# A change to a kernel

A Trainium2 kernel in Tile. Each change is traced through the code before it is run; then its result is given, and at the end why.

## The inputs

The reference program's inputs, by name, type and shape:

~~~text
x: float32 [8, 64, 64, 256]
L0_conv_w_qkv: float32 [256, 512]
L0_conv_b_qkv: float32 [512]
L0_conv_dw_kernel: float32 [3, 3, 256, 1]
L0_conv_dw_bias: float32 [256]
L0_conv_w_out: float32 [256, 256]
L0_conv_b_out: float32 [256]
L1_conv_wf: float32 [256, 32]
L1_conv_bf: float32 [32]
L1_conv_uf: float32 [1, 32]
L1_conv_wg: float32 [256, 32]
L1_conv_bg: float32 [32]
L1_conv_ug: float32 [1, 32]
L1_conv_wh: float32 [256, 32]
L1_conv_bh: float32 [32]
L1_conv_uh: float32 [1, 32]
L1_conv_wv: float32 [32, 256]
L1_conv_bv: float32 [256]
L1_conv_uv: float32 [1, 256]
L1_conv_gamma: float32 [1]
~~~

## The kernel

This version passes the check below. Parts that the changes do not touch are left out, as marked.

~~~python
from collections import defaultdict, deque
from contextlib import ExitStack
from functools import cache, partial
from types import SimpleNamespace
import concourse.bass as bass
import concourse.tile as tile
from concourse import mybir
from concourse._compat import with_exitstack
from concourse.masks import make_identity
F32 = mybir.dt.float32
I32 = mybir.dt.int32
AF = mybir.ActivationFunctionType
ALU = mybir.AluOpType
AX = mybir.AxisListType
P = 128
C = 256
H = W = 64
N = H * W
TB = 512
NB = N // TB
D = 32
NQ = P // D
L2_EPS = 1e-12
SUM_MAX, SUM_MIN = 1e20, 1e-20
# ... lines 25 to 34 stand in the diff
    def __init__(self, pieces, due=0, needs=(), after=(), ready=0, bank=False):
        self.pieces, self.due, self.ready = deque(pieces), due, ready
        self.needs, self.after, self.bank = list(needs), list(after), bank
        self.done, self.end, self.first = False, 0.0, None
    def begin(self):
        return max((n.end for n in self.needs), default=0.0)
    def work(self, engine):
        return sum(d for _, chain in self.pieces for e, d in chain if e == engine)
class Flow:
    def __init__(self):
        self.t = 0
        self.clock = dict(pe=0.0, act=0.0, dve=0.0)
        self.lanes = dict(pe=[], turn=[], act=[], dve=[], sp=[])
        self.open = None
        self.held = None
        self.exp_end = 0.0
    def add(self, lane, *args, **kw):
        task = Task(*args, **kw)
        task.lane = lane
        self.lanes[lane].append(task)
        return task
    def run(self, task):
        fn, chain = task.pieces.popleft()
# ... lines 58 to 84 left out
    def fill_pe(self, late):
        limit = self.exp_end + LAG - DRAIN
        begun = self.clock["pe"]
        while True:
# ... lines 89 to 92 left out
            total, rate = 0.0, 0.0
# ... lines 94 to 97 left out
            for k in sorted(tasks, key=lambda k: (k is not self.open, k.due)):
                chain = dict(k.pieces[0][1])
# ... lines 100 to 119 left out
    def fill_dve(self):
        until = self.clock["pe"]
        while self.clock["dve"] < until:
            now = self.clock["dve"]
            tasks = self.waiting("dve")
            ready = [k for k in tasks if k.begin() <= now + 0.05]
# ... lines 126 to 132 left out
    def step(self, scores, values):
# ... lines 134 to 142 left out
        for task in sorted(self.waiting("turn"), key=lambda k: k.due):
# ... lines 144 to 148 left out
        self.held = values
# ... lines 150 to 154 left out
        for task in self.waiting("sp"):
# ... lines 156 to 161 left out
def part_of(n, terms):
    w = TB // HALVES
    return n % terms, slice(n // terms * w, (n // terms + 1) * w)
def product(nc, out, lhsT, rhs, start=True, stop=True):
    for r in range(lhsT.shape[1] // D):
        nc.tensor.matmul(out[quad(r), :], lhsT=lhsT[:, quad(r)], rhs=rhs, start=start, stop=stop)
# ... lines 168 to 186 left out
):
    nc = tc.nc
    B = xT.shape[0]
    PSUM = bass.MemoryType.PSUM
    const = ctx.enter_context(tc.tile_pool(name="const", bufs=1))
    ps_mm = ctx.enter_context(tc.tile_pool(name="ps_mm", bufs=2, space=PSUM))
    def mm_tile(name):
        return ps_mm.tile([P, TB], F32, tag="mm", name=name)
    ident = const.tile([P, P], F32, name="ident")
    make_identity(nc, ident)
    ones = const.tile([P, P], F32, name="ones")
    nc.gpsimd.memset(ones, 1.0)
    wqkv_sb = const.tile([P, 2, 2 * C], F32, name="wqkv_sb")
    nc.sync.dma_start(out=wqkv_sb, in_=w_qkv.rearrange("(k p) m -> p k m", p=P))
    bqkv_sb = const.tile([P, 4], F32, name="bqkv_sb")
    nc.sync.dma_start(out=bqkv_sb, in_=b_qkv)
    dw_sb = const.tile([P, 2, 9], F32, name="dw_sb")
    nc.scalar.dma_start(out=dw_sb, in_=dw)
    nc.vector.tensor_scalar_mul(dw_sb, dw_sb, 1.0 / 6.0)
    dwb_sb = const.tile([P, 2], F32, name="dwb_sb")
    nc.scalar.dma_start(out=dwb_sb, in_=dw_bias)
    wout_sb = const.tile([P, 2, C], F32, name="wout_sb")
# ... lines 209 to 216 stand in the diff
        prep = prep_ctx.enter_context(tc.tile_pool(name="prep", bufs=2))
        def rows(ap, n, name):
            t = prep.tile([P, n], F32, name=name, bufs=1)
            nc.scalar.dma_start(out=t, in_=ap.to_broadcast([P, n]))
            return t
        u_r = [rows(ufgh[z], D, f"u_r{z}") for z in range(3)]
        uv_r = rows(uv, C, "uv_r")
        gam = rows(gamma, 1, "gam")
        raw = prep.tile([P, 2, 3, D], F32, name="raw", bufs=1)
        for z in range(3):
            nc.scalar.dma_start(
                out=raw[:, :, z, :], in_=wfgh[z].rearrange("(k p) m -> p k m", p=P)
            )
        bout_c = prep.tile([P, 2], F32, name="bout_c", bufs=1)
# ... lines 231 to 237 stand in the diff
            nc.scalar.dma_start(out=wv_raw[quad(r), :], in_=wv)
        def rsqrt_of(total, name):
            t = prep.tile([P, 1], F32, tag="sn_t", name=f"{name}_t")
            nc.vector.tensor_scalar_max(t, total, L2_EPS)
            nc.scalar.activation(t, t, AF.Sqrt)
            r = prep.tile([P, 1], F32, tag="sn_r", name=f"{name}_r")
            nc.vector.reciprocal(r, t)
            return r
        def inv_sigma(name, w3, u_r, kp):
            kc, n = len(w3), w3[0].shape[1]
            prod = prep.tile([P, C], F32, tag="sn_p", name=f"{name}_p")
            pv = prod[:kp, : kc * n].rearrange("p (k n) -> p k n", k=kc)
            for k in range(kc):
                nc.vector.tensor_mul(pv[:, k, :], w3[k], u_r[:kp, :])
            a = prep.tile([P, 2], F32, tag="sn_a", name=f"{name}_a")
            nc.vector.tensor_reduce(a[:kp, :kc], pv, AX.X, ALU.add)
            a2 = prep.tile([P, 2], F32, tag="sn_a2", name=f"{name}_a2")
            nc.vector.tensor_mul(a2[:kp, :kc], a[:kp, :kc], a[:kp, :kc])
            pa = mm_tile(f"{name}_pa")
            nc.tensor.matmul(
                pa[:, :kc], lhsT=ones[:kp, :], rhs=a2[:kp, :kc], start=True, stop=True
            )
            ss = prep.tile([P, 1], F32, tag="sn_s", name=f"{name}_s")
            nc.vector.tensor_reduce(ss, pa[:, :kc], AX.X, ALU.add)
            ra = rsqrt_of(ss, f"{name}_a")
            va = prep.tile([P, 2], F32, tag="sn_v", name=f"{name}_v")
            nc.vector.tensor_scalar_mul(va[:kp, :kc], a[:kp, :kc], ra[:kp])
            vb = prep.tile([P, 2, P], F32, tag="sn_vb", name=f"{name}_vb")
            for k in range(kc):
                nc.vector.tensor_scalar_mul(vb[:kp, k, :], ones[:kp, :], va[:kp, k : k + 1])
            pb = mm_tile(f"{name}_pb")
            for k in range(kc):
                nc.tensor.matmul(
                    pb[:, :n], lhsT=vb[:kp, k, :], rhs=w3[k], start=(k == 0), stop=(k == kc - 1)
                )
            bs = prep.tile([P, C], F32, tag="sn_b", name=f"{name}_b")
            nc.vector.tensor_copy(bs[:, :n], pb[:, :n])
            nc.vector.tensor_mul(prod[:, :n], bs[:, :n], bs[:, :n])
            nc.vector.tensor_reduce(ss, prod[:, :n], AX.X, ALU.add)
            rb = rsqrt_of(ss, f"{name}_b")
            nc.vector.tensor_scalar_mul(prod[:, :n], bs[:, :n], rb)
            nc.vector.tensor_mul(prod[:, :n], prod[:, :n], bs[:, :n])
            sg = prep.tile([P, 1], F32, tag="sn_g", name=f"{name}_g")
            nc.vector.tensor_reduce(sg, prod[:, :n], AX.X, ALU.add)
            inv = prep.tile([P, 1], F32, tag="sn_i", name=f"{name}_i")
            nc.vector.reciprocal(inv, sg)
            return inv
        for z in range(3):
            inv = inv_sigma("fgh"[z], [raw[:, k, z, :] for k in range(2)], u_r[z], P)
            nc.vector.tensor_scalar_mul(raw[:, :, z, :], raw[:, :, z, :], inv)
        fgh = raw.rearrange("p k z d -> p k (z d)")
        woutT = prep.tile([P, 2, C], F32, name="woutT", bufs=1)
        for k in range(2):
            pt = mm_tile(f"wt_{k}")
            for m in range(2):
                nc.tensor.transpose(
                    pt[:, m * P : (m + 1) * P], wout_sb[:, m, k * P : (k + 1) * P], ident
                )
            nc.vector.tensor_copy(woutT[:, k, :], pt[:, :C])
        for m in range(2):
            pw = mm_tile(f"wc_{m}")
            for k in range(2):
                nc.tensor.matmul(
                    pw[:, : 3 * D],
                    lhsT=woutT[:, k, m * P : (m + 1) * P],
                    rhs=fgh[:, k, :],
                    start=(k == 0),
                    stop=(k == 1),
# ... lines 306 to 326 stand in the diff
        pools = ExitStack()
        sfx = "e" if exact else ""
        out_bufs = 1 if exact else 2
        state = pools.enter_context(tc.tile_pool(name=f"state{sfx}", bufs=1))
        xpool = pools.enter_context(tc.tile_pool(name=f"xpool{sfx}", bufs=2))
        work = pools.enter_context(tc.tile_pool(name=f"work{sfx}", bufs=2))
        dram = pools.enter_context(
            tc.tile_pool(name=f"dram{sfx}", bufs=2, space=bass.MemoryType.DRAM)
        )
        ptp = pools.enter_context(tc.tile_pool(name=f"ptp{sfx}", bufs=3))
        ps_sc = pools.enter_context(tc.tile_pool(name=f"ps_sc{sfx}", bufs=1, space=PSUM))
        ps_av = pools.enter_context(tc.tile_pool(name=f"ps_av{sfx}", bufs=1, space=PSUM))
# ... lines 339 to 345 stand in the diff
        def sc_tile(name):
            return all_scores
        def weights_of(sc, name, scale):
            pt = ptp.tile([P, NQ, TB], F32, tag="pt", name=name)
            nc.scalar.activation(pt, sc, AF.Exp, scale=scale)
            return pt
        def reciprocals(pz, rt, name):
            zt = work.tile([P, TB], F32, tag="zt", name=f"zt_{name}", bufs=1)
            nc.vector.transpose(zt, pz)
            z = zt.rearrange("p (b j) -> p b j", j=D)[:, :, 0]
            nc.vector.reciprocal(rt, z)
            rr = work.tile([P, TB], F32, tag="rr", name=f"rr_{name}", bufs=1)
            nc.vector.transpose(
                rr.rearrange("p (b j) -> p b j", j=D),
                rt.unsqueeze(2).to_broadcast([P, TB // D, D]),
            )
            return rr
        def negated_rows(negm, name):
            pm = mm_tile(f"pm_{name}")
            for r in range(NQ):
                for c in range(4):
                    nc.tensor.matmul(
                        pm[r * D : r * D + 1, c * P : (c + 1) * P],
                        lhsT=negm[:, c, r : r + 1],
                        rhs=ident,
                        start=True,
                        stop=True,
                    )
            nm = work.tile([P, TB], F32, tag="nm", name=f"nm_{name}", bufs=1)
            for r in range(NQ):
                row = slice(r * D, r * D + 1)
                nc.vector.tensor_copy(nm[row, :], pm[row, :])
            return nm
        def image(b):
# ... lines 380 to 386 stand in the diff
            def load(i):
                xt[i] = xpool.tile([P, 2, TB], F32, tag="x", name=f"x_{b}_{i}")
                nc.sync.dma_start(out=xt[i], in_=load_x(b, i))
            def project(i, m, n):
                if n == 0:
                    part[i, m] = mm_tile(f"pq_{b}_{i}_{m}")
                pq = part[i, m]
                k, cols = part_of(n, 2)
                product(
                    nc, pq[:, cols], wqkv_sb[:, k, m * P : (m + 1) * P], xt[i][:, k, cols],
                    k == 0, k == 1,
                )
                if n < 2 * HALVES - 1:
                    return
                bias = bqkv_sb[:, m : m + 1]
                if m == 0:
                    qh[i] = work.tile([P, TB], F32, tag="qh", name=f"qh_{b}_{i}")
                    nc.scalar.activation(qh[i], pq, AF.Identity, bias=bias)
                elif m == 1:
                    for wq in range(2):
                        nc.scalar.activation(
# ... lines 408 to 414 left out
                            bias=bias,
# ... lines 416 to 419 left out
                else:
                    kn[i] = work.tile([P, TB], F32, tag="kn", name=f"kn_{b}_{i}", bufs=1)
                    nc.scalar.activation(kn[i], pq, AF.Identity, bias=bias)
                    nc.scalar.activation(
# ... lines 424 to 426 left out
                        bias=bias,
                    )
            def swish(i, half):
# ... lines 430 to 432 left out
                v = state.tile(
                    [P, 10, W + 2], F32, tag=f"hv{half}", name=f"hv_{b}_{i}_{half}",
                    bufs=HV[half],
# ... lines 436 to 465 left out
            def values(kind, i):
                k = sources(kind, i)[1]
                pt = mm_tile(f"pv_{b}_{kind}_{i}")
                for c in range(4):
                    cols = slice(c * P, (c + 1) * P)
                    product(nc, pt[:, cols], k[:, cols], ident)
                vs[kind, i] = work.tile([P, 4, P], F32, tag="vs", name=f"vs_{b}_{kind}_{i}")
                nc.scalar.copy(vs[kind, i], pt.rearrange("p (c d) -> p c d", c=4))
            def window_unit(kind, i):
                nm = f"{b}_{'hv'[kind]}{i}"
                u = {}
                def maxima():
                    q, k = sources(kind, i)
                    negm = work.tile([P, 4, NQ], F32, tag="negm", name=f"negm_{nm}")
                    for c in range(4):
                        sc = sc_tile(f"sm_{nm}_{c}")
                        for r in range(NQ):
                            nc.tensor.matmul(
                                sc[:, r, :], lhsT=q[quad(r), c * P : (c + 1) * P],
                                rhs=k[quad(r), :], start=True, stop=True,
                            )
                        nc.vector.tensor_reduce(negm[:, c, :], sc, AX.X, ALU.max, negate=True)
                    u["nm"] = negated_rows(negm, nm)
                def scores(c):
# ... lines 490 to 492 left out
                    sc = sc_tile(f"s_{nm}_{c}")
# ... lines 494 to 505 left out
                def weighted(c):
                    if c == 0:
                        u["num"] = ps_av.tile([P, TB], F32, tag="num", name=f"num_{nm}")
# ... lines 509 to 513 left out
                def add():
                    u["acc"] = work.tile([P, NQ, TB], F32, tag="acc", name=f"acc_{nm}", bufs=1)
                    nc.vector.tensor_add(u["acc"], u.pop(0), u.pop(1))
                def sums(z):
                    if z == "acc":
                        u["sum"] = ps_av.tile([P, TB], F32, tag="sum", name=f"sum_{nm}")
# ... lines 520 to 525 left out
                def release():
                    u["num_sb"] = work.tile(
                        [P, TB], F32, tag="nums" if kind else "ctxh", name=f"nums_{nm}"
                    )
                    nc.scalar.copy(u["num_sb"], u["num"])
                def norm():
                    num = u["num_sb"]
                    rr = reciprocals(u["sum"], recs()[:, kind * NB + i, :], nm)
                    nc.vector.tensor_mul(num, num, rr)
                    u["ctx"] = num
                    if kind:
                        u["ctx"] = work.tile([P, NQ, P], F32, tag="shuf", name=f"shuf_{nm}")
                        via = dram.tile([P, NQ, P], F32, tag="via", name=f"via_{nm}")
                        nc.sync.dma_start(out=via, in_=num.rearrange("p (j c) -> p j c", j=4))
                        for j in range(4):
                            nc.sync.dma_start(
                                out=u["ctx"][quad(j), :, :],
                                in_=via.rearrange("(r d) j c -> d j r c", d=D)[:, j],
# ... lines 544 to 629 stand in the diff
                        maxima()
# ... lines 631 to 638 stand in the diff
                            nc.tensor.matmul(
                                sc[:, r, :], lhsT=ones[row, :], rhs=u["nm"][row, :],
                                start=False, stop=True,
                            )
                    u[c] = weights_of(sc, f"p_{nm}_{c}", 1.0)
                def weighted(c):
                    if c == 0:
# ... lines 646 to 653 stand in the diff
                        u["acc"] = work.tile([P, NQ, TB], F32, tag="acc", name=f"acc_{nm}", bufs=1)
                        nc.vector.tensor_add(u["acc"], u.pop(0), u.pop(1))
                    else:
                        nc.vector.tensor_add(u["acc"], u["acc"], u.pop(c))
# ... lines 658 to 702 stand in the diff
        units, t = [], 0
        def place(u, kind):
            nonlocal t
            u.t, u.kind = t, kind
            units.append(u)
            t += u.steps
        place(ims[0].h[0], "h")
        for n, im in enumerate(ims):
            for u in im.h[1:]:
                place(u, "h")
            for u in im.v:
                place(u, "v")
            if n + 1 < len(ims):
                place(ims[n + 1].h[0], "h")
            elif exact:
                place(
                    SimpleNamespace(steps=12, scores=lambda c: None, weighted=lambda c: None), ""
                )
# ... lines 721 to 727 stand in the diff
            task = Task([])
            task.done, task.step = True, t
            weights[t] = task
            return task
        weights = {}
        for u in units:
            if not u.kind:
                continue
            e = u.t + u.steps
# ... lines 737 to 743 stand in the diff
                    )
                    if c == 1:
                        in_turn("acc", task)
# ... lines 747 to 760 stand in the diff
                )
                in_turn("acc", acc)
                sums = []
                for z, need, due in (("acc", acc, 4), (2, w[2], 5), (3, w[3], 6)):
                    sums.append(
                        flow.add(
                            "pe", [(partial(u.sums, z), [("pe", PROD)])], u.t + due,
                            [need], sums[-1:], ready=u.t + due - 1,
                        )
                    )
                in_turn("sum", sums[0])
                last_users["acc"].append(sums[0])
                for c, task in ((0, acc), (1, acc), (2, sums[1]), (3, sums[2])):
                    readers[u.t + c].append(task)
                total = sums[2]
            u.released = flow.add("act", [(u.release, [("act", COPY)])], e, ready=e)
            shuffle = [("dma", SHUFFLE)] if u.kind == "v" else []
# ... lines 778 to 795 left out
        def product_pieces(f, n, *end):
            pieces = [(partial(f, k), [("pe", PROD / HALVES)]) for k in range(n * HALVES)]
            pieces[-1] = (pieces[-1][0], [("pe", PROD / HALVES), *end])
            return pieces
        for n, im in enumerate(ims):
            last = ims[n - 1] if n else None
            h, v, l = im.h, im.v, im.l
            near, far, sw, cv, pv = {}, {}, {}, {}, {}
            im.near, im.far = near, far
            for i in range(NB):
                u = h[i]
                after = [sw[i - 2, 0], pv[0, i - 2]] if i > 1 else []
                ready = h[i - 1].t if i else max(0, u.t - 4)
                for m in (0, 2):
                    near[i, m] = flow.add(
                        "pe", product_pieces(partial(im.project, i, m), 2, ("act", EVICT)),
                        u.t - 1, [], after, ready, True,
                    )
                pv[0, i] = flow.add(
                    "pe", [(partial(im.values, 0, i), [("pe", PROD), ("act", COPY)])], u.t,
                    [near[i, 2]], [], max(0, u.t - 3), True,
# ... lines 817 to 830 stand in the diff
                        [cv[i - HV[half], half]] if i >= HV[half] else [],
                    )
                    for k in [i - 1] * (i > 0) + [i] * (i == NB - 1):
                        due = (h[k].t if not half else v[k].t) + 8
                        tap = flow.add(
                            "act", [(partial(im.conv, k, half, (0,)), [("act", EVICT)])],
                            due - 5, [sw[k, half], sw[i, half]],
                            last.results[k] if last else [],
                        )
                        taps = [
                            (partial(im.conv, k, half, (q,)), [("dve", TAP)]) for q in range(1, 9)
                        ]
                        cv[k, half] = flow.add("dve", taps, due, [tap])
            for i in range(NB):
                pv[1, i] = flow.add(
                    "pe", [(partial(im.values, 1, i), [("pe", PROD), ("act", COPY)])], v[i].t,
                    [far[k, 3] for k in range(NB)], [], v[i].t - 3, True,
                )
            context = {}
            for kind, us in enumerate((h, v)):
                for i, u in enumerate(us):
                    context[kind, i] = flow.add(
# ... lines 853 to 889 stand in the diff
            if u.kind == "v":
                two_behind("shuf", u.normed, *u.shuffled)
        for n, im in enumerate(ims):
            for i in range(1 if n else 0, NB):
                more = [] if n else [im.far[i, 1], im.far[i, 3]]
                load(im, i, im.near[i, 0], im.near[i, 2], *more)
            if n + 1 < len(ims):
                nxt = ims[n + 1]
                load(nxt, 0, nxt.near[0, 0], nxt.near[0, 2])
                for i in range(NB):
                    load(nxt, i, nxt.far[i, 1], nxt.far[i, 3])
        def unit_scores(u, c):
            if u.kind:
                flow.require(*u.ahead.get(c, ()), *readers.pop(u.t + c - 3, ()))
            u.scores(c)
            if u.kind:
# ... lines 906 to 912 left out
        with tc.manual_schedule():
            last = None
            for u in units:
                for c in range(u.steps):
                    flow.step(partial(unit_scores, u, c), partial(unit_values, u, c, last))
                last = u
            flow.drain()
# ... lines 920 to 922 left out
    attention(
# ... lines 924 to 926 left out
        exact=False,
    )
    check = ctx.enter_context(tc.tile_pool(name="check", bufs=1))
# ... lines 930 to 936 left out
    total = check.tile([1, 1], F32, name="total")
# ... lines 938 to 941 left out
    with tc.If(fine < 2 * P):
        with tc.For_i(0, B) as b:
            attention(
# ... lines 945 to 948 left out
                lambda b, m: out[bass.ds(b * C + m * P, P), :],
                exact=True,
            )
def kernel(**inputs):
    import numpy as np
    import concourse.bacc as bacc
    from concourse.bass_utils import run_bass_kernel_spmd
    a = {k.split("_", 2)[-1] if k != "x" else k: np.asarray(v) for k, v in inputs.items()}
    B = a["x"].shape[0]
    def columns(v, n):
        return v.reshape(n, P).T
    laid = {
        "xT": a["x"].reshape(B, N, C).transpose(0, 2, 1),
        "w_qkv": a["w_qkv"],
        "b_qkv": columns(a["b_qkv"], 4),
        "dw": a["dw_kernel"].reshape(9, 2, P).transpose(2, 1, 0),
        "dw_bias": columns(a["dw_bias"], 2),
# ... lines 966 to 972 stand in the diff
        "uv": a["uv"],
        "gamma": a["gamma"].reshape(1, 1),
    }
    nc = bacc.Bacc("TRN2", target_bir_lowering=False, num_devices=1)
    arrays, args = {}, []
    for name, v in laid.items():
        v = np.ascontiguousarray(v)
        arrays[f"in_{name}"] = v
        args.append(
            nc.dram_tensor(f"in_{name}", v.shape, mybir.dt.from_np(v.dtype), kind="ExternalInput").ap()
        )
    args.append(nc.dram_tensor("out_0", (B * C, N), F32, kind="ExternalOutput").ap())
# ... lines 985 to 987 left out
    out = np.asarray(r.results[0]["out_0"]).reshape(B, C, N)
    return np.ascontiguousarray(out.transpose(0, 2, 1)).reshape(B, H, W, C)
~~~

## The check

Each version is built for the chip and then run in the instruction-level simulator with its race detector on. The run must end, and the outputs must be finite and agree with the reference within bounds. A version can fail by a data race, a semaphore race, a deadlock, NaN or inf, wrong values, a read of memory that it has not written, or a refusal by the build. The simulator fills memory that was never written with NaN and refuses most reads of bytes that still belong to an earlier tile. Tile gives a tile its slot at its first write; tiles of one tag take their slots in the order in which the code first writes them, while other ready work may be reordered; a deadlock over slots is found when the kernel is built.

## Change 1, to the kernel above

~~~diff
--- before.py
+++ after.py
@@ -25,10 +25,10 @@
 def quad(r):
     return slice(r * D, (r + 1) * D)
 HALVES = 2
-HV = (3, 6)
-SCORES, VALUES, PROD, TURN, DRAIN = 0.96, 0.88, 0.86, 0.4, 0.11
+HV = (3, 5)
+SCORES, VALUES, PROD, TURN, DRAIN = 0.96, 0.88, 0.86, 0.65, 0.11
 EXP, EVICT, COPY, VIEW = 1.8, 0.62, 0.52, 0.42
-ADD, FOLD, NORM, SWISH, TAP, CONTEXT = 2.36, 1.9, 2.5, 1.15, 0.77, 1.85
+ADD, NORM, SWISH, TAP, CONTEXT = 2.36, 2.5, 1.15, 0.77, 1.85
 PE_LAG, LAG = 0.28, 0.1
 SHUFFLE, LOAD, HALO = 8.0, 4.5, 2.6
 class Task:
@@ -209,8 +209,9 @@
     nc.scalar.dma_start(out=wout_sb, in_=w_out.rearrange("(k p) m -> p k m", p=P))
     nc.vector.tensor_scalar_mul(wout_sb, wout_sb, 1.0 / 6.0)
     wcomb = const.tile([P, 2, 3 * D], F32, name="wcomb")
-    bcomb = const.tile([3 * D, 1], F32, name="bcomb")
-    wv_sb = const.tile([P, C], F32, name="wv_sb")
+    bcomb = const.tile([P, 2], F32, name="bcomb")
+    wv_sb = const.tile([P, NQ, C], F32, name="wv_sb")
+    nc.gpsimd.memset(wv_sb, 0.0)
     bias_o = const.tile([P, 2], F32, name="bias_o")
     def second_layer_weights():
         prep_ctx = ExitStack()
@@ -231,7 +232,7 @@
         nc.scalar.dma_start(out=bout_c, in_=b_out)
         bv_c = prep.tile([P, 2], F32, name="bv_c", bufs=1)
         nc.scalar.dma_start(out=bv_c, in_=bv)
-        b_raw = prep.tile([3 * D, 1], F32, name="b_raw", bufs=1)
+        b_raw = prep.tile([P, 2], F32, name="b_raw", bufs=1)
         nc.scalar.dma_start(out=b_raw, in_=bfgh)
         wv_raw = prep.tile([P, C], F32, name="wv_raw", bufs=1)
         for r in range(NQ):
@@ -306,21 +307,27 @@
                 )
             nc.vector.tensor_copy(wcomb[:, m, :], pw[:, : 3 * D])
         pb = mm_tile("bc")
-        for k in range(2):
-            nc.tensor.matmul(
-                pb[: 3 * D, 0:1],
-                lhsT=fgh[:, k, :],
-                rhs=bout_c[:, k : k + 1],
-                start=(k == 0),
-                stop=(k == 1),
+        for z, names in enumerate(((0, 1, 0, 1), (2, 2, 2, 2))):
+            for r, name in enumerate(names):
+                for k in range(2):
+                    nc.tensor.matmul(
+                        pb[quad(r), z : z + 1],
+                        lhsT=fgh[:, k, quad(name)],
+                        rhs=bout_c[:, k : k + 1],
+                        start=(k == 0),
+                        stop=(k == 1),
+                    )
+        nc.vector.tensor_add(bcomb, pb[:, 0:2], b_raw)
+        inv = inv_sigma("v", [wv_raw[:D, :]], uv_r, D)
+        for r in range(NQ):
+            nc.vector.tensor_scalar(
+                wv_sb[quad(r), r, :], wv_raw[quad(r), :], inv[quad(r)], gam[quad(r)],
+                ALU.mult, ALU.mult,
             )
-        nc.vector.tensor_add(bcomb, pb[: 3 * D, 0:1], b_raw)
-        inv = inv_sigma("v", [wv_raw[:D, :]], uv_r, D)
-        nc.vector.tensor_scalar(wv_sb, wv_raw, inv, gam, ALU.mult, ALU.mult)
         nc.vector.scalar_tensor_tensor(bias_o, bv_c, gam, bout_c, ALU.mult, ALU.add)
         prep_ctx.close()
     second_layer_weights()
-    seen = [const.tile([P, 3 * NB, TB // D], F32, name=f"seen{i}") for i in range(2)]
+    seen = [const.tile([P, 2 * NB + 2, TB // D], F32, name=f"seen{i}") for i in range(2)]
     for t in seen:
         nc.gpsimd.memset(t, 1.0)
     def attention(images, load_x, out_rows, exact):
@@ -339,7 +346,7 @@
         qv = state.tile([P, NB, TB], F32, name="qv")
         kv = state.tile([P, NB, TB], F32, name="kv")
         act = [state.tile([P, 2, TB], F32, name=f"act{i}") for i in range(NB)]
-        f4 = state.tile([P, NB, P], F32, name="f4")
+        f4 = state.tile([P, N], F32, name="f4")
         gq = state.tile([P, 2, TB], F32, name="gq")
         h_sb = state.tile([P, N // P, D], F32, name="h_sb")
         all_scores = ps_sc.tile([P, NQ, TB], F32, name="s_all")
@@ -380,7 +387,9 @@
             hv, qh, kh, kn, xt, vs, part = {}, {}, {}, {}, {}, {}, {}
             @cache
             def recs():
-                return work.tile([P, 3 * NB, TB // D], F32, tag="recs", name=f"recs_{b}")
+                return work.tile(
+                    [P, 2 * NB + 2, TB // D], F32, tag="recs", name=f"recs_{b}", bufs=out_bufs
+                )
             def note():
                 for t, op in zip(seen, (ALU.max, ALU.min)):
                     nc.vector.tensor_tensor(t, t, recs(), op)
@@ -544,86 +553,84 @@
                             )
                 def context():
                     a = act[i][:, kind, :]
-                    t = work.tile([P, TB], F32, tag="tmp", name=f"tmp_{nm}", bufs=1)
                     if kind:
-                        def view(ap):
-                            return ap.rearrange("p (s h m) -> p h s m", s=8, h=4)
-                        nc.vector.tensor_tensor(
-                            view(t),
-                            u["ctx"].rearrange("p h (s m) -> p h s m", s=8),
-                            view(a),
-                            ALU.add,
-                        )
+                        av = a.rearrange("p (s h m) -> p h s m", s=8, h=4)
+                        ctx = u["ctx"].rearrange("p h (s m) -> p h s m", s=8)
                     else:
-                        nc.vector.tensor_add(t, u["ctx"], a)
+                        av, ctx = a, u["ctx"]
+                    nc.vector.tensor_tensor(av, ctx, av, ALU.add)
                     r = work.tile([P, TB], F32, tag="relu", name=f"ct_{nm}")
-                    nc.vector.tensor_scalar(r, t, 3.0, 0.0, ALU.add, ALU.max)
-                    nc.vector.scalar_tensor_tensor(a, r, 6.0, t, ALU.min, ALU.mult)
+                    nc.vector.tensor_scalar(r, a, 3.0, 0.0, ALU.add, ALU.max)
+                    nc.vector.scalar_tensor_tensor(a, r, 6.0, a, ALU.min, ALU.mult)
                 return SimpleNamespace(
                     steps=4, scores=scores, weighted=weighted, add=add, sums=sums,
                     release=release, norm=norm, context=context,
                 )
-            def next_layer(i):
-                st = {}
-                def project_fgh(n):
-                    if n == 0:
-                        st["pf"] = mm_tile(f"pf_{b}_{i}")
-                    pf = st["pf"]
-                    k, cols = part_of(n, 2)
-                    product(
-                        nc, pf[:, cols], wcomb[:, k, :], act[i][:, k, cols], k == 0, k == 1
-                    )
-                    if n < 2 * HALVES - 1:
-                        return
-                    t = work.tile([P, TB], F32, tag="fgh", name=f"fgh_{b}_{i}", bufs=1)
-                    st["t"] = t
-                    nc.scalar.activation(t[: 3 * D, :], pf[: 3 * D, :], AF.Identity, bias=bcomb)
+            def fgh_tile(name):
+                return work.tile([P, TB], F32, tag="fgh", name=f"{name}_{b}")
+            def project_fg(p, n):
+                if n == 0:
+                    part["fg", p] = mm_tile(f"pf_{b}_{p}")
+                pf = part["fg", p]
+                k, cols = part_of(n, 2)
+                for r in range(NQ):
+                    nc.tensor.matmul(
+                        pf[quad(r), cols],
+                        lhsT=wcomb[:, k, quad(r % 2)],
+                        rhs=act[2 * p + r // 2][:, k, cols],
+                        start=(k == 0), stop=(k == 1),
+                    )
+                if n < 2 * HALVES - 1:
+                    return
+                t = fgh_tile(f"fg{p}")
+                nc.scalar.activation(t, pf, AF.Identity, bias=bcomb[:, 0:1])
+                for i in (2 * p, 2 * p + 1):
+                    z = i % 2 * 2
                     for r in range(NQ):
-                        nc.sync.dma_start(
-                            out=f4[quad(r), i, :], in_=t[quad(0), r * P : (r + 1) * P]
-                        )
-                    nc.sync.dma_start(out=gq[quad(i % NQ), i // NQ, :], in_=t[quad(1), :])
-                def turn_h():
-                    ph = mm_tile(f"ph_{b}_{i}")
+                        nc.sync.dma_start(out=f4[quad(r), i * TB : (i + 1) * TB], in_=t[quad(z)])
+                    nc.sync.dma_start(out=gq[quad(i % NQ), i // NQ, :], in_=t[quad(z + 1)])
+            def project_h(z, n):
+                if n == 0:
+                    part["h", z] = mm_tile(f"phd_{b}_{z}")
+                pf = part["h", z]
+                k, cols = part_of(n, 2)
+                for r in range(NQ):
+                    nc.tensor.matmul(
+                        pf[quad(r), cols],
+                        lhsT=wcomb[:, k, quad(2)],
+                        rhs=act[z * NQ + r][:, k, cols],
+                        start=(k == 0), stop=(k == 1),
+                    )
+                if n == 2 * HALVES - 1:
+                    part["ht", z] = fgh_tile(f"h{z}")
+                    nc.scalar.activation(part["ht", z], pf, AF.Identity, bias=bcomb[:, 1:2])
+            def turn_h(z):
+                ph = mm_tile(f"ph_{b}_{z}")
+                for c in range(4):
+                    cols = slice(c * P, (c + 1) * P)
+                    nc.tensor.transpose(ph[:, cols], part["ht", z][:, cols], ident)
+                nc.vector.tensor_copy(
+                    h_sb[:, z * 16 : (z + 1) * 16, :].rearrange("p (r c) d -> p c r d", c=4),
+                    ph.rearrange("p (c r d) -> p c r d", c=4, d=D),
+                )
+            def global_unit(z):
+                nm = f"{b}_l{z}"
+                u = {}
+                def maxima():
+                    m = work.tile([P, 4, NQ, NB], F32, tag="max", name=f"max_{nm}", bufs=1)
                     for c in range(4):
-                        nc.tensor.transpose(
-                            ph[:, c * D : (c + 1) * D],
-                            st["t"][quad(2), c * P : (c + 1) * P],
-                            ident[quad(2), quad(2)],
-                        )
-                    nc.vector.tensor_copy(
-                        h_sb[:, i * 4 : (i + 1) * 4, :],
-                        ph[:, : 4 * D].rearrange("p (c d) -> p c d", d=D),
-                    )
-                return project_fgh, turn_h
-            def global_unit(j):
-                nm = f"{b}_l{j}"
-                u = {}
-                def queries():
-                    u["g"] = work.tile([P, TB], F32, tag="g4", name=f"g4_{nm}")
-                    for r in range(NQ):
-                        nc.sync.dma_start(
-                            out=u["g"][quad(r), :], in_=gq[quad(j % NQ), j // NQ, :]
-                        )
-                def maxima():
-                    m = work.tile([P, 4, 2, NQ], F32, tag="max", name=f"max_{nm}")
-                    for c in range(4):
-                        for z in range(2):
-                            sc = sc_tile(f"sm_{nm}_{c}_{z}")
+                        for i in range(NB):
+                            sc = sc_tile(f"sm_{nm}_{c}_{i}")
                             for r in range(NQ):
                                 nc.tensor.matmul(
                                     sc[:, r, :],
-                                    lhsT=u["g"][quad(r), c * P : (c + 1) * P],
-                                    rhs=f4[quad(r), z * 4 : (z + 1) * 4, :],
+                                    lhsT=gq[quad(r), z, c * P : (c + 1) * P],
+                                    rhs=f4[quad(r), i * TB : (i + 1) * TB],
                                     start=True, stop=True,
                                 )
-                            nc.vector.tensor_reduce(m[:, c, z, :], sc, AX.X, ALU.max)
-                    one = work.tile([P, 4], F32, tag="max1", name=f"max1_{nm}")
-                    nc.vector.tensor_reduce(
-                        one, m.rearrange("p c z r -> p c (z r)"), AX.X, ALU.max, negate=True
-                    )
+                            nc.vector.tensor_reduce(m[:, c, :, i], sc, AX.X, ALU.max)
                     negm = work.tile([P, 4, NQ], F32, tag="negm", name=f"negm_{nm}")
-                    nc.vector.tensor_copy(negm, one.unsqueeze(2).to_broadcast([P, 4, NQ]))
+                    nc.vector.tensor_reduce(negm, m, AX.X, ALU.max, negate=True)
                     u["nm"] = negated_rows(negm, nm)
                 def scores(c):
                     if exact and c == 0:
@@ -631,8 +638,8 @@
                     sc = sc_tile(f"s_{nm}_{c}")
                     for r in range(NQ):
                         nc.tensor.matmul(
-                            sc[:, r, :], lhsT=f4[quad(r), c, :], rhs=u["g"][quad(r), :],
-                            start=True, stop=not exact,
+                            sc[:, r, :], lhsT=f4[quad(r), c * P : (c + 1) * P],
+                            rhs=gq[quad(r), z, :], start=True, stop=not exact,
                         )
                         if exact:
                             row = slice(r * D, r * D + 1)
@@ -646,8 +653,8 @@
                         u["num"] = ps_av.tile([P, TB], F32, tag="num", name=f"num_{nm}")
                     for r in range(NQ):
                         nc.tensor.matmul(
-                            u["num"][quad(r), :], lhsT=h_sb[:, c * 4 + r, :], rhs=u[c][:, r, :],
-                            start=(c == 0), stop=(c == NB - 1),
+                            u["num"][quad(r), :], lhsT=h_sb[:, c, :], rhs=u[c][:, r, :],
+                            start=(c == 0), stop=(c == 4 * NB - 1),
                         )
                 def add(c):
                     if c == 1:
@@ -658,45 +665,46 @@
                 def release():
                     u["num_sb"] = work.tile([P, TB], F32, tag="nums", name=f"nums_{nm}")
                     nc.scalar.copy(u["num_sb"], u["num"])
-                def fold():
-                    acc = u.pop("acc")
-                    nc.vector.tensor_add(acc[:, 0:2, :], acc[:, 0:2, :], acc[:, 2:4, :])
-                    u["total"] = work.tile([P, TB], F32, tag="total", name=f"total_{nm}", bufs=1)
-                    nc.vector.tensor_add(u["total"], acc[:, 0, :], acc[:, 1, :])
                 def sums():
                     u["sum"] = ps_av.tile([P, TB], F32, tag="sum", name=f"sum_{nm}")
-                    product(nc, u["sum"], ones, u["total"])
+                    for r in range(NQ):
+                        nc.tensor.matmul(
+                            u["sum"][quad(r), :], lhsT=ones[:, :D], rhs=u["acc"][:, r, :],
+                            start=True, stop=True,
+                        )
                 def norm():
-                    rr = reciprocals(u["sum"], recs()[:, 2 * NB + j, :], nm)
+                    rr = reciprocals(u["sum"], recs()[:, 2 * NB + z, :], nm)
                     nc.vector.tensor_mul(u["num_sb"], u["num_sb"], rr)
-                    if j == NB - 1 and not exact:
+                    if z and not exact:
                         note()
-                def result(m, n):
+                def result(r, m, n):
+                    j = z * NQ + r
                     if n == 0:
-                        u["po"] = mm_tile(f"po_{nm}_{m}")
-                    po = u["po"]
+                        part["o", j, m] = mm_tile(f"po_{nm}_{r}_{m}")
+                    po = part["o", j, m]
                     rows = slice(m * P, (m + 1) * P)
                     k, cols = part_of(n, 3)
                     product(
                         nc,
                         po[:, cols],
-                        wv_sb[:, rows] if k == 2 else wout_sb[:, k, rows],
+                        wv_sb[:, r, rows] if k == 2 else wout_sb[:, k, rows],
                         u["num_sb"][:, cols] if k == 2 else act[j][:, k, cols],
                         k == 0,
                         k == 2,
                     )
                     if n == 3 * HALVES - 1:
-                        ot = work.tile([P, TB], F32, tag="ot", name=f"ot_{nm}_{m}", bufs=out_bufs)
+                        ot = work.tile([P, TB], F32, tag="ot", name=f"ot_{nm}_{r}_{m}", bufs=out_bufs)
                         nc.scalar.activation(ot, po, AF.Identity, bias=bias_o[:, m : m + 1])
                         nc.sync.dma_start(out=out_rows(b, m)[:, j * TB : (j + 1) * TB], in_=ot)
                 return SimpleNamespace(
-                    steps=NB, queries=queries, scores=scores, weighted=weighted, add=add,
-                    release=release, fold=fold, sums=sums, norm=norm, result=result,
+                    steps=4 * NB, scores=scores, weighted=weighted, add=add,
+                    release=release, sums=sums, norm=norm, result=result,
                 )
             return SimpleNamespace(
                 load=load, project=project, swish=swish, conv=conv, values=values,
-                next_layer=next_layer, h=[window_unit(0, i) for i in range(NB)],
-                v=[window_unit(1, i) for i in range(NB)], l=[global_unit(j) for j in range(NB)],
+                project_fg=project_fg, project_h=project_h, turn_h=turn_h,
+                h=[window_unit(0, i) for i in range(NB)],
+                v=[window_unit(1, i) for i in range(NB)], l=[global_unit(z) for z in range(2)],
             )
         flow = Flow()
         ims = [image(b) for b in images]
@@ -721,7 +729,7 @@
             for u in im.l:
                 place(u, "l")
         readers = defaultdict(list)
-        last_users = dict(acc=[], sum=[], total=[])
+        last_users = dict(acc=[], sum=[])
         def in_turn(tag, task):
             task.after += last_users[tag][-1:]
         def weights_ready(t):
@@ -737,7 +745,7 @@
             w = [weights_ready(u.t + c) for c in range(u.steps)]
             if u.kind == "l":
                 chain = None
-                for c in range(1, NB):
+                for c in range(1, u.steps):
                     task = flow.add(
                         "dve", [(partial(u.add, c), [("dve", ADD)])], u.t + c + 1,
                         [w[c]] + ([w[0]] if c == 1 else [chain]), ready=u.t + c + 1,
@@ -747,14 +755,11 @@
                         readers[u.t].append(task)
                     readers[u.t + c].append(task)
                     chain = task
-                fold = flow.add("dve", [(u.fold, [("dve", FOLD)])], e, [chain], ready=e)
-                in_turn("total", fold)
-                last_users["acc"].append(fold)
                 total = flow.add(
-                    "pe", [(u.sums, [("pe", PROD)])], e + 2, [fold], ready=e
+                    "pe", [(u.sums, [("pe", PROD)])], e + 2, [chain], ready=e
                 )
                 in_turn("sum", total)
-                last_users["total"].append(total)
+                last_users["acc"].append(total)
             else:
                 acc = flow.add(
                     "dve", [(u.add, [("dve", ADD)])], u.t + 2, w[:2], ready=u.t + 2
@@ -817,14 +822,14 @@
                 )
                 for m in (1, 3):
                     after = [sw[i - 1, 1]] if m == 3 and i else []
-                    ready, due = (last.l[i].t, last.l[i].t + 9) if last else (0, u.t + 1)
+                    ready, due = (last.l[0].t + 8 * i, last.l[0].t + 8 * i + 9) if last else (0, u.t + 1)
                     end = (("act", 2 * (VIEW if m == 1 else EVICT)),)
                     far[i, m] = flow.add(
                         "pe", product_pieces(partial(im.project, i, m), 2, *end), due,
                         [], after, ready, True,
                     )
                 for half in range(2):
-                    due = u.t + 2 if not half else (last.l[i].t + 10) if last else u.t + 6
+                    due = u.t + 2 if not half else (last.l[0].t + 8 * i + 10) if last else u.t + 6
                     sw[i, half] = flow.add(
                         "dve", [(partial(im.swish, i, half), [("dve", SWISH), ("dma", HALO)])],
                         due, [far[i, 3] if half else near[i, 2]],
@@ -853,37 +858,51 @@
                         "dve", [(u.context, [("dve", CONTEXT)])], u.t + (12 if kind else 10),
                         [cv[i, kind], u.normed],
                     )
-            pf, turned, im.results = {}, {}, {}
-            for i in range(NB):
-                project_fgh, turn_h = im.next_layer(i)
-                pf[i] = flow.add(
-                    "pe", product_pieces(project_fgh, 2, ("act", EVICT)),
-                    min(v[i].t + 15, l[0].t + i - 2), [context[0, i], context[1, i]],
-                    [turned[i - 1]] if i else [], 0, True,
-                )
-                turned[i] = flow.add(
-                    "turn", [(turn_h, [("pe", TURN), ("dve", 0.3)])], l[0].t + i, [pf[i]]
-                )
-            for j, u in enumerate(l):
-                u.asked = flow.add(
-                    "sp", [(u.queries, [("dma", 4.0)])], l[j - 1].t + 2 if j else u.t - 4,
-                    [pf[j]], ready=l[j - 1].t + 1 if j else 0,
-                )
-                im.results[j] = [
-                    flow.add(
-                        "pe", product_pieces(partial(u.result, m), 3, ("act", EVICT)),
-                        u.t + u.steps + 9, [u.normed], [], 0, True,
-                    )
-                    for m in range(2)
-                ]
+            pf, ph, turned, im.results = {}, {}, {}, {}
+            order = []
+            for kind, k in (("f", 0), ("f", 1), ("h", 0), ("f", 2), ("f", 3), ("h", 1)):
+                after = order[-1:]
+                if kind == "f":
+                    due = l[0].t + (max(0, 8 * k - 4) if k > 1 else -2)
+                    pf[k] = flow.add(
+                        "pe", product_pieces(partial(im.project_fg, k), 2, ("act", EVICT), ("dma", 4.0)),
+                        due, [context[z, i] for z in range(2) for i in (2 * k, 2 * k + 1)],
+                        [*after, *([turned[0]] if k == 3 else [])], 0, True,
+                    )
+                    order.append(pf[k])
+                else:
+                    due = l[0].t + 16 * k - 1
+                    ph[k] = flow.add(
+                        "pe", product_pieces(partial(im.project_h, k), 2, ("act", EVICT)),
+                        due, [context[z, i] for z in range(2) for i in range(4 * k, 4 * k + 4)],
+                        after, 0, True,
+                    )
+                    order.append(ph[k])
+                    turned[k] = flow.add(
+                        "turn", [(partial(im.turn_h, k), [("pe", TURN), ("dve", TAP)])], due + 1, [ph[k]]
+                    )
+            for z, u in enumerate(l):
+                for r in range(NQ):
+                    im.results[z * NQ + r] = [
+                        flow.add(
+                            "pe", product_pieces(partial(u.result, r, m), 3, ("act", EVICT)),
+                            u.t + u.steps + 6 + (4 if z else 6) * r + 2 * m, [u.normed], [], 0, True,
+                        )
+                        for m in range(2)
+                    ]
             for i in range(NB):
                 h[i].ahead = {0: [near[i, 0], near[i, 2]]}
                 v[i].ahead = {0: [*far.values()]}
-                l[i].ahead = {c: [pf[c], turned[c]] for c in range(NB)}
-                l[i].ahead[0] = [*l[i].ahead[0], l[i].asked]
-                h[i].values, v[i].values, l[i].values = [pv[0, i]], [pv[1, i]], []
+                h[i].values, v[i].values = [pv[0, i]], [pv[1, i]]
                 h[i].used, v[i].used = [context[0, i]], [v[i].normed]
-                l[i].used, v[i].shuffled = im.results[i], [context[1, i]]
+                v[i].shuffled = [context[1, i]]
+            l[0].ahead = {0: [pf[0], pf[1], turned[0]], 16: [pf[2], turned[1]], 24: [pf[3]]}
+            l[1].ahead = {}
+            for z, u in enumerate(l):
+                u.values = []
+                u.used = [k for r in range(NQ) for k in im.results[z * NQ + r]]
+            if exact:
+                l[0].ahead = {0: [*order, *turned.values()]}
         for k, u in enumerate(units):
             if u.kind:
                 two_behind("ctxh" if u.kind == "h" else "nums", u.released, *u.used)
@@ -966,7 +985,9 @@
         "w_out": a["w_out"],
         "b_out": columns(a["b_out"], 2),
         "wfgh": np.stack([a["wf"], a["wg"], a["wh"]]),
-        "bfgh": np.concatenate([a["bf"], a["bg"], a["bh"]]).reshape(3 * D, 1),
+        "bfgh": np.stack(
+            [np.concatenate([a[k] for k in ks]) for ks in (["bf", "bg"] * 2, ["bh"] * NQ)], axis=1
+        ),
         "ufgh": np.stack([a["uf"], a["ug"], a["uh"]]),
         "wv": a["wv"],
         "bv": columns(a["bv"], 2),
~~~

### Trace

**1. The diff, hunk by hunk.**
- Constants: `HV` (3,6) to (3,5) shrinks tag `hv1`; `FOLD` goes; `TURN` is a scheduling cost.
- Weights: `bcomb` is [128,2], `wv_sb` [128,4,256] with a GpSimd memset, `b_raw` [128,2], plus the host layout of `bfgh`.
- Prep: 16 small matmuls into tile `bc`, and four quadrant `tensor_scalar` writes.
- `seen` and `recs` have 18 rows instead of 24; `recs` gets `bufs=out_bufs`.
- `f4` is [128,4096].
- `context` runs in place and tag `tmp` goes.
- `next_layer` becomes `project_fg`, `project_h`, `turn_h`; tag `fgh` gets two slots.
- `global_unit`: two units of 32 steps; tags `g4`, `max1` and `total` go, and `max` has one slot.
- Schedule: new tasks, `ahead`, `used`, `last_users` and due times.

**2. Bias prep.** For z=0 the names are f,g,f,g; for z=1 all are h. Each `pb[quad(r), z:z+1]` is a closed pair k=0, k=1. When z=1 starts in quadrant r, does it destroy column 0? The Trainium skill's PSUM page says `first_mm` clears bits, not data, and group z=0 is already closed, so column 0 stands. All 128 rows of both columns are written before `tensor_add(bcomb, pb[:, 0:2], b_raw)`. Host: four 32-vectors concatenated, then stacked on axis 1, give (128,2) in the same f,g,f,g / h order, for 1-D biases. One PSUM input, one SBUF input: legal.

**3. `wv_sb`.** The memset zeroes 4×256 columns, then `wv_sb[quad(r), r, :]` gets wv·inv·gam. `inv[quad(r)]` and `gam[quad(r)]` start in the quadrant of `wv_raw[quad(r)]`. `inv` has 128 rows, since `vb` spans 128 output columns. The memset and the writes overlap and are tracked. In `result`, `wv_sb[:, r, rows]` is zero outside quadrant r, so the product takes only `num_sb` quadrant r. The other rows are multiplied by zero, harmless if finite; step 6 checks that.

**4. `project_fg` and its DMAs.** p=0: quadrants 0,1 are f,g of `act[0]`, quadrants 2,3 f,g of `act[1]`. p=3: `act[6]`, `act[7]`. Copies: i=2p gives z=0, i=2p+1 gives z=2; `t[quad(z)]` is f and `t[quad(z + 1)]` is g. Shapes [32,512] match on both sides, and dim 0 alone carries partitions. `f4` columns i·512.. are filled in all four quadrants; `gq[quad(i % 4), i // 4]` holds g of tile i.

**5. `project_h`, `turn_h`.** Quadrant r of `part["ht", z]` is h of tile 4z+r. The transpose of column block c puts element (r,d) at `ph[:, c*128 + r*32 + d]`. The destination view `"p (r c) d -> p c r d"` addresses row 16z+4r+c, the key chunk 4·(4z+r)+c. Check: tile 5, chunk 2 is z=1, r=1, row 22 = 5·4+2. It closes. The transposes fill one 2 KiB bank exactly.

**6. The global unit.** Step c: `f4[quad(r), c*P:(c+1)*P]` against `gq[quad(r), z, :]`; each r has its own bank of `all_scores`, so the four row tiles do not share a bank. `weighted(c)` uses `h_sb[:, c, :]`, the same chunk, start at c=0 and stop at c=31, into four column tiles of one bank with K=128. `acc` adds 32 tiles; `sums` reduces `acc[:, r, :]` over 128 keys into quadrant r. `reciprocals` takes column 0 of each 32×32 block after the transpose, a separate value per quadrant, as needed. All rows of `num_sb` are therefore finite. `j = z*NQ + r` matches the query tile.

**7. Exact maxima.** `m[:, c, :, i]` is [128,4], written for c 0..3 and i 0..7, 32 writes that cover the tile. The final reduction over i gives [128,4,4]. `negated_rows` puts `negm[:, c, r]` in row 32r, and scores r adds row 32r. Per-query maxima are correct. l[1] overwrites `nm` only after l[0]'s scores(31).

**8. Readiness.** l[0] step 0 requires pf[0], pf[1] (chunks 0–15, `gq` z=0) and turned[0] (rows 0–15). Step 16 requires pf[2] (16–23) and turned[1]; step 24 requires pf[3]. l[1] needs nothing more, as `gq` z=1 comes from pf[2], pf[3]. Exact requires everything at step 0, before `maxima`.

**9. `fgh` slots.** Order fg0, fg1, h0, fg2, fg3, h1, forced by `after = order[-1:]`. h0 reuses fg0, whose DMA reads were issued inside its own piece. fg3 reuses h0: is turn_h(0) traced first? `[turned[0]] if k == 3` says so. The next image's fg1 reuses h1; turned[1] was forced at step 16. No open reader remains.

**10. `acc`, `sum`, `pt`.** With `fold` gone, `last_users["acc"].append(total)` names the last reader of `acc`. l[1]'s first add comes after l[0].total, which needs only the chain and the previous `sum` user; no cycle. Each `pt` slot: `readers.pop(u.t + c - 3)` forces the add or `sums` task that reads the tile of step c-3, and `weighted` of that step ran two steps earlier.

**11. `HV[1]` = 5 and the longer units.** sw[5,1] follows cv[0,1], which follows the previous image's results[0], available once l[0] is normed. far[7,3] follows sw[6,1], then cv[1,1], then results[1]. The load of near[1] queues behind the far loads. All this is demanded at h[1] or later, after l[1]. sw[7,0] follows cv[4,0] and results[4], which needs l[1].normed; no l step depends on it. The ring does not close on itself.

**12. `act` and `recs`.** `context` reads and writes the same elements with the same view, so in-place use is elementwise. The next image's conv waits for `last.results[k]`. `recs` rows 0..17 are written before `note`: row 16 by l[0].norm, row 17 just before. The next h[0] writes the other slot; exact has one image per body and no `note`.

**13. Space.** Growth: f4 12288, wv_sb 3072, fgh 2048, max 256, together 17664. The main savings: tmp 2048, g4 4096, total 2048, hv1 2640, seen 768, recs 768, together 12368; the small `max1` goes too. Net is about +5296 bytes. The visible fast-mode sum, before slots are rounded up to 32 bytes: const 14448; state 16384+16384+32768+16384+4096+4096+7920+13200 = 111232; xpool 8192; ptp 24576; work 49408 without `kh`. Total 207856. If `kh` has two slots, 211952 against about 208 KiB. The declarations of `kh` and of any temporary in `swish` are left out, so the sum cannot be finished; nothing printed exceeds the limit.

**14. Cost chains.** `("act", EVICT), ("dma", 4.0)` adds dma to a PE chain; swish already uses a dma link on another lane. `run` is left out.

**15. Weighing.** Values, slots and ordering close on printed lines. The riskiest new access is fg3 taking h0's `fgh` slot, closed by `[turned[0]] if k == 3`. The remaining doubt is the tight SBUF total, a possible build refusal. The forecast is a pass.

Verdict before the run: it passes the check (chance of passing: 75 in 100).

### Result

The version passed the check.

## Why change 1 passed

A near version deadlocked:

~~~text
DeadlockException: Deadlock detected!
Tile recs_1_3004 (needed by I-3007, InstReciprocal from kernel.py::363) is waiting for a slot of tag 'recs' of pool 'work' (bufs=1); all of that tag's slots are held by recs_0_674.
Tile p_0_l0_5_3087 (needed by I-3088, InstActivation from kernel.py::357) is waiting for a slot of tag 'pt' of pool 'ptp' (bufs=3); all of that tag's slots are held by p_0_l0_2_2983, p_0_l0_3_3015, p_0_l0_4_3044.
Tile x_1_3_3208 (needed by I-3209, InstDMACopy from kernel.py::398) is waiting for a slot of tag 'x' of pool 'xpool' (bufs=2); all of that tag's slots are held by x_1_1_2793, x_1_2_3038.
[cut]
~~~

From that version to this one:

~~~diff
--- before.py
+++ after.py
@@ -389,5 +389,5 @@
             def recs():
                 return work.tile(
-                    [P, 2 * NB + 2, TB // D], F32, tag="recs", name=f"recs_{b}", bufs=1
+                    [P, 2 * NB + 2, TB // D], F32, tag="recs", name=f"recs_{b}", bufs=out_bufs
                 )
             def note():
~~~

The tightest place is the `recs` tile of two images in flight. `place(ims[n + 1].h[0], "h")` puts the next image's first window unit before the current image's two global units. Its `norm` therefore writes `recs_1` early in l[0]. `recs_0` is still live: l[0] and l[1] write rows 16 and 17, and `note()` reads it only in `if z and not exact`, in l[1]'s `norm`. `bufs=out_bufs` gives two slots in the fast mode, so `recs_1` takes the second.

The near version had `bufs=1`. Its message says `recs_1_3004`, needed by the reciprocal I-3007, waits for the slot held by `recs_0_674`. That reciprocal is on VectorE, and so are l[0]'s adds. Likely the adds queued behind it could not run, so `p_0_l0_2_2983`, `p_0_l0_3_3015` and `p_0_l0_4_3044` kept all three `pt` slots and `p_0_l0_5_3087` waited. l[1]'s `note()` was then out of reach.

The deciding rule comes from the message and the task's Tile rules: a tile gets its slot at first write, and, when all of that tag's slots are held, only once an earlier tile of the tag is released. The kernel before the change used the pool's default of two slots. In the exact mode one slot serves: `attention` seems to take one image per loop body, though its argument is left out, and `note()` is not called.

On a chip. No chip run of this version is shown, and a pass in the simulator leaves that open.

The trace in hindsight. The forecast was right, and step 12 decided it: "The next h[0] writes the other slot". It gave no reason why two slots are needed, namely that h[0] is placed before l[0]; step 15 named the `fgh` slot as the riskiest access instead.

Step 13's visible sum stands: the printed `work` tags give 49408 without `kh` when `nm`, `negm` and `max` are left out. Those three are written only through `maxima`, which the global unit calls under `if exact and c == 0`; the window unit's call is left out of the print. The total is then 207856, or 211952 with two `kh` slots, before rounding, a little under the limit of about 208 KiB, and tiles in left-out lines could still have exceeded the limit. The pass settles that doubt: the left-out declarations fit. It also settles step 14's `dma` link. Step 10's remark on `weighted` and step 13's total leaned on left-out lines.

To carry over. When a change sets the slot count of a tag whose tile lives for a whole image, find the last reader of the old tile and the first write of the next one in the placed unit order, and check that the write does not need the old slot before that reader can run.
